# A change to a kernel

A Trainium2 kernel in Tile. Each change is traced through the code before it is run; then its result is given, and at the end why.

## The inputs

From the reference program:

~~~python
kernel_name = 'mk_seq_preln_d1_jaxref_r2_9c740d'
~~~

The reference program's inputs, by name, type and shape:

~~~text
L0_attn_x: float32 [8, 1024, 512]
L0_attn_W_DQ: float32 [512, 128]
L0_attn_W_UQ: float32 [128, 512]
L0_attn_W_QR: float32 [128, 256]
L0_attn_W_DKV: float32 [512, 128]
L0_attn_W_UK: float32 [128, 512]
L0_attn_W_UV: float32 [128, 512]
L0_attn_W_KR: float32 [512, 16]
L0_attn_W_O: float32 [512, 512]
L0_ffn_w_gate: float32 [1408, 512]
L0_ffn_w_up: float32 [1408, 512]
L0_ffn_w_down: float32 [512, 1408]
~~~

## The kernel

This version passes the check below.

~~~python
from collections import deque
from contextlib import ExitStack
import numpy as np
import concourse.bass as bass
import concourse.tile as tile
from concourse import mybir
from concourse.masks import make_identity
from concourse._compat import with_exitstack
F32 = mybir.dt.float32
U32 = mybir.dt.uint32
AF = mybir.ActivationFunctionType
ALU = mybir.AluOpType
AX = mybir.AxisListType
PSUM = bass.MemoryType.PSUM
P = 128
B, S, D = 8, 1024, 512
NH, DH, DR = 16, 32, 16
LAT = 128
FF = 1408
EPS = 1e-5
NQ = NH // 4
U = 512
NT = U // P
NDC = D // P
NFC = FF // P
BLK = 16
FCH = [(0, 512), (512, 512), (1024, 384)]
SM_SCALE = 1.0 / float(np.sqrt(np.float32(DH + DR)))
E_HI = float(np.exp(80.0 * SM_SCALE))
E_LO = float(np.exp(-80.0 * SM_SCALE))
EXP_MASK = 0x7F800000
MAGIC = 1.5 * 2.0**22
BELOW_ONE = 1.0 - 2.0**-24
@with_exitstack
def tile_mla_then_fp4_ffn(
    ctx: ExitStack,
    tc: tile.TileContext,
    x: bass.AP,
    w_dq: bass.AP,
    w_q: bass.AP,
    w_dkv: bass.AP,
    w_uk: bass.AP,
    w_uv: bass.AP,
    w_kr: bass.AP,
    w_o: bass.AP,
    w_gate: bass.AP,
    w_up: bass.AP,
    w_down: bass.AP,
    rope: bass.AP,
    fold: bass.AP,
    out: bass.AP,
):
    nc = tc.nc
    const = ctx.enter_context(tc.tile_pool(name="const", bufs=1))
    p1 = ctx.enter_context(tc.tile_pool(name="p1", bufs=1))
    p2 = ctx.enter_context(tc.tile_pool(name="p2", bufs=2))
    p3 = ctx.enter_context(tc.tile_pool(name="p3", bufs=3))
    p4 = ctx.enter_context(tc.tile_pool(name="p4", bufs=4))
    small = ctx.enter_context(tc.tile_pool(name="small", bufs=2))
    ps_sc = ctx.enter_context(tc.tile_pool(name="ps_sc", bufs=1, space=PSUM))
    ps_av = ctx.enter_context(tc.tile_pool(name="ps_av", bufs=1, space=PSUM))
    ps_t = ctx.enter_context(tc.tile_pool(name="ps_t", bufs=3, space=PSUM))
    dram = ctx.enter_context(
        tc.tile_pool(name="dram", bufs=2 * B * NT, space=bass.MemoryType.DRAM)
    )
    ET = mybir.EngineType
    ctx.enter_context(tc.manual_schedule(engines={ET.PE, ET.DVE, ET.Activation}))
    class Clock:
        pe = dve = act = 0.0
        shape = None
        soon, later = deque(), deque()
        def lay(self, q):
            cost, run, _, ready = q.popleft()
            self.dve = max(self.dve, ready) + cost
            run()
        def fill(self, until):
            while True:
                for q in (self.soon, self.later):
                    if q and max(self.dve, q[0][3]) + q[0][0] <= until and q[0][3] <= self.dve:
                        break
                else:
                    return
                self.lay(q)
        def need(self, key):
            for q in (self.soon, self.later):
                n = max((i + 1 for i, x in enumerate(q) if x[2] == key), default=0)
                for _ in range(n):
                    self.lay(q)
    clk = Clock()
    def mm(dst, par=1, **kw):
        shape = kw.get("tile_position", ()) and "rows" or dst.shape[0]
        clk.pe += 0.00168 * dst.shape[-1] / par + (0.1 if shape != clk.shape else 0.0)
        clk.shape = shape
        nc.tensor.matmul(dst, **kw)
    def on_dve(cost, ready, run):
        clk.fill(ready)
        clk.dve = max(clk.dve, ready) + cost
        run()
    def on_act(cost, run):
        clk.act = max(clk.act, clk.pe + 0.3) + cost
        run()
    def copy_out(dst, src):
        on_act(0.1 + 0.0009 * src.free_size(), lambda: nc.scalar.copy(dst, src))
    def slack(cost, run, key, soon=False, ready=0.0):
        (clk.soon if soon else clk.later).append((cost, run, key, ready))
    ident = const.tile([P, P], F32, name="ident")
    make_identity(nc, ident)
    ones = const.tile([P, DH], F32, name="ones")
    nc.vector.memset(ones, 1.0)
    neg_half = const.tile([P, 1], F32, name="neg_half")
    nc.vector.memset(neg_half, -0.5)
    wdq = const.tile([P, NDC, LAT], F32, name="wdq")
    wdkv = const.tile([P, NDC, LAT], F32, name="wdkv")
    wkr = const.tile([P, NDC, 32], F32, name="wkr")
    wqc = const.tile([P, NH, DH], F32, name="wqc")
    wqr = const.tile([P, NH, DH], F32, name="wqr")
    wuk = const.tile([P, NH, DH], F32, name="wuk")
    wuv = const.tile([P, NH * DH], F32, name="wuv")
    rope_sb = const.tile([P, S], F32, name="rope_sb")
    fold_sb = const.tile([P, 32], F32, name="fold_sb")
    wg_T = const.tile([P, NDC, FF], F32, name="wg_T")
    wu_T = const.tile([P, NDC, FF], F32, name="wu_T")
    wd_T = const.tile([P, NFC, D], F32, name="wd_T")
    def rows_of(u, t):
        b, hf = divmod(u, 2)
        r0 = hf * U + t * P
        return b, slice(r0, r0 + P)
    def load_x(u, t, pool, tag):
        b, rows = rows_of(u, t)
        xt = pool.tile([P, D], F32, tag=tag, name=f"{tag}_{u}_{t}")
        nc.sync.dma_start(out=xt, in_=x[b, rows, :])
        return xt
    xls = {(0, t): load_x(0, t, p2, "xl") for t in range(2)}
    nc.scalar.dma_start(out=wdkv, in_=w_dkv.rearrange("(c p) n -> p c n", p=P))
    nc.scalar.dma_start(out=wdq, in_=w_dq.rearrange("(c p) n -> p c n", p=P))
    nc.scalar.dma_start(out=wkr, in_=w_kr.rearrange("(c p) n -> p c n", p=P)[:, :, 32:64])
    for g in range(4):
        nc.scalar.dma_start(out=rope_sb[32 * g : 32 * g + 32, :], in_=rope[32:64, :])
        nc.scalar.dma_start(out=fold_sb[32 * g : 32 * g + 32, :], in_=fold[32:64, 32:64])
    by_head = lambda w: w.rearrange("p (h n) -> p h n", n=64)
    nc.scalar.dma_start(out=wqc, in_=by_head(w_q)[:, :, 0:32])
    nc.scalar.dma_start(out=wqr, in_=by_head(w_q)[:, :, 32:64])
    nc.scalar.dma_start(out=wuk, in_=by_head(w_uk)[:, :, 0:32])
    nc.scalar.dma_start(out=wuv, in_=w_uv)
    def bank(name):
        return ps_t.tile([P, 512], F32, tag="t", name=name)
    def turn(src, dst, n):
        pt = bank("pt").rearrange("p (n k) -> p n k", k=P)
        for i in range(n):
            nc.tensor.transpose(pt[:, i, :], src[:, i * P : (i + 1) * P], ident)
            clk.pe += 0.11
        on_act(0.56, lambda: nc.scalar.copy(dst, pt[:, 0:n, :]))
    def quantize(q, width, key):
        nb = width // BLK
        q3 = q.rearrange("p (b k) -> p b k", k=BLK)
        got = {}
        def amax():
            got["sc"] = sc = p1.tile([P, 88], F32, tag="sc", name="sc")[:, :nb]
            got["rs"] = rs = p1.tile([P, 88], F32, tag="rs", name="rs")[:, :nb]
            nc.vector.tensor_reduce(rs, q3, AX.X, ALU.max, apply_absolute_value=True)
        def scales():
            sc, rs = got["sc"], got["rs"]
            nc.vector.tensor_scalar(sc, rs, 1.0 / 6.0, None, ALU.mult)
            nc.vector.scalar_tensor_tensor(rs, sc, -4.0, rs, ALU.mult, ALU.add)
            nc.vector.scalar_tensor_tensor(rs, sc, -2.0, rs, ALU.mult, ALU.add)
            nc.vector.scalar_tensor_tensor(sc, rs, 1.0 / 6.0, sc, ALU.mult, ALU.add)
            nc.vector.tensor_scalar(sc, sc, 1e-12, None, ALU.max)
            nc.vector.reciprocal(rs, sc)
        slack(0.06 + 0.0011 * width, amax, key)
        slack(1.1 + 0.008 * nb, scales, key)
        for o in range(0, width, 512):
            step = min(512, width - o)
            part, bl = q[:, o : o + step], slice(o // BLK, (o + step) // BLK)
            nbl = step // BLK
            part3 = part.rearrange("p (b k) -> p b k", k=BLK)
            def times(which, part3=part3, bl=bl, nbl=nbl):
                by = got[which][:, bl].unsqueeze(2).to_broadcast([P, nbl, BLK])
                if which == "sc":
                    nc.vector.tensor_tensor(part3, part3, by, ALU.mult)
                else:
                    nc.vector.scalar_tensor_tensor(
                        part3, part3, BELOW_ONE, by, ALU.mult, ALU.mult
                    )
            def steps(part=part, step=step):
                got["m"] = m = p1.tile([P, 512], F32, tag="m", name="m")[:, :step]
                nc.vector.tensor_scalar(
                    m.bitcast(U32), part.bitcast(U32), EXP_MASK, None, ALU.bitwise_and
                )
                nc.vector.tensor_scalar(m, m, 1.0, MAGIC, ALU.max, ALU.mult)
            def to_grid(op, part=part):
                nc.vector.tensor_tensor(part, part, got["m"], op)
            pass_cost = 0.06 + 0.00125 * step
            slack(pass_cost, lambda f=times: f("rs"), key)
            slack(1.2 * pass_cost, steps, key)
            slack(pass_cost, lambda f=to_grid: f(ALU.add), key)
            slack(pass_cost, lambda f=to_grid: f(ALU.subtract), key)
            slack(pass_cost, lambda f=times: f("sc"), key)
    def weight_pieces():
        chunks = []
        for c in range(NFC):
            rows = slice(c * P, (c + 1) * P)
            chunks.append((w_gate[rows, :], wg_T[:, :, rows], D))
            chunks.append((w_up[rows, :], wu_T[:, :, rows], D))
        for c in range(NDC):
            rows = slice(c * P, (c + 1) * P)
            for off, width in FCH:
                f0 = off // P
                chunks.append(
                    (w_down[rows, off : off + width], wd_T[:, f0 : f0 + width // P, rows], width)
                )
        raws = {}
        def load(i):
            src, _, width = chunks[i]
            raws[i] = p2.tile([P, FF], F32, tag="h", name="wraw")[:, :width]
            nc.sync.dma_start(out=raws[i], in_=src)
            quantize(raws[i], width, ("w", i))
        def piece(i):
            _, dst, width = chunks[i]
            if i == 0:
                load(0)
                load(1)
            clk.need(("w", i))
            turn(raws.pop(i), dst, width // P)
            if i + 2 < len(chunks):
                load(i + 2)
        return [(0.5, lambda i=i: piece(i)) for i in range(len(chunks))]
    def normed(xt, key):
        got = {}
        def stats():
            st = small.tile([P, 6], F32, tag="st", name="st")
            got["mv"] = mv = small.tile([P, 2], F32, tag="mv", name="mv")
            ve = small.tile([P, 1], F32, tag="ve", name="ve")
            got["rstd"] = rstd = small.tile([P, 1], F32, tag="rstd", name="rstd")
            nc.vector.bn_stats(st, xt)
            nc.vector.bn_aggr(mv, st)
            nc.vector.tensor_scalar(ve, mv[:, 1:2], EPS, None, ALU.add)
            nc.gpsimd.tensor_tensor(rstd, ve, neg_half, ALU.pow)
        def scaled():
            nc.vector.tensor_scalar(
                xt, xt, got["mv"][:, 0:1], got["rstd"], ALU.subtract, ALU.mult
            )
        return [(0.9, stats, key), (0.5, scaled, key)]
    def begin_norms(jobs, soon=False):
        parts = [normed(*job) for job in jobs]
        for k in range(2):
            for part in parts:
                slack(*part[k], soon)
    proj = {}
    def project_pieces(u):
        hf = u % 2
        state = {}
        def fetch(*ts):
            for t in ts:
                if (u, t) not in xls:
                    xls[u, t] = load_x(u, t, p2, "xl")
        def norms(*ts):
            begin_norms([(xls[u, t], ("x", u, t)) for t in ts], True)
        def rows_turned(t):
            g, k = divmod(t, 2)
            if k == 0:
                state["xnT"] = p1.tile([P, NDC, 256], F32, tag="xnT", name=f"xnT_{u}_{g}")
            clk.need(("x", u, t))
            turn(xls.pop((u, t)), state["xnT"][:, :, k * P : (k + 1) * P], NDC)
        def latent(g, w, dst):
            cols = slice(g * 256, (g + 1) * 256)
            pp = bank("pp")
            for i in range(NDC):
                mm(
                    pp[:, :256],
                    lhsT=w[:, i, :],
                    rhs=state["xnT"][:, i, :],
                    start=(i == 0),
                    stop=(i == NDC - 1),
                )
            copy_out(dst[:, cols], pp[:, :256])
        def rotation(g):
            if g == 0:
                proj[u] = tuple(
                    pool.tile([P, U], F32, tag=tag, name=f"{tag}_{u}")
                    for pool, tag in ((p2, "cq"), (p2, "ckv"), (p3, "kr"))
                )
            pr = bank("pr")
            for i in range(NDC):
                mm(
                    pr[32 * i : 32 * i + 32, :256],
                    par=4,
                    lhsT=wkr[:, i, :],
                    rhs=state["xnT"][:, i, :],
                    start=True,
                    stop=True,
                )
            krp = p1.tile([P, 256], F32, tag="krp", name="krp")
            tab = rope_sb[:, hf * U + g * 256 : hf * U + (g + 1) * 256]
            on_dve(
                0.4, clk.pe + 0.3, lambda: nc.vector.tensor_tensor(krp, pr[:, :256], tab, ALU.mult)
            )
            state["krp"] = krp
            latent(g, wdkv, proj[u][1])
        def rotated(g):
            latent(g, wdq, proj[u][0])
            pf = bank("pf")
            for i in range(4):
                mm(
                    pf[32 * i : 32 * i + 32, :256],
                    par=4,
                    lhsT=fold_sb,
                    rhs=state["krp"],
                    start=True,
                    stop=True,
                )
            copy_out(proj[u][2][:, g * 256 : (g + 1) * 256], pf[:, :256])
        def both(*fs):
            for f in fs:
                f()
        return [
            (0.0, lambda: fetch(0, 1)),
            (0.01, lambda: norms(0, 1)),
            (0.5, lambda: rows_turned(0)),
            (0.5, lambda: both(lambda: rows_turned(1), lambda: fetch(2, 3))),
            (2.3, lambda: both(lambda: rotation(0), lambda: norms(2, 3))),
            (2.2, lambda: rotated(0)),
            (0.5, lambda: rows_turned(2)),
            (0.5, lambda: rows_turned(3)),
            (2.3, lambda: rotation(1)),
            (2.2, lambda: rotated(1)),
        ]
    values = {}
    def project_v(u):
        _, ckv, _ = proj[u]
        v = p2.tile([P, NT, NH * DH], F32, tag="v", name=f"v_{u}")
        for t in range(NT):
            pv = bank("pv")
            mm(pv, lhsT=ckv[:, t * P : (t + 1) * P], rhs=wuv, start=True, stop=True)
            copy_out(v[:, t, :], pv)
        values[u] = v
    keys, quads = {}, {}
    def quad_pieces(u, hq):
        b, hf = divmod(u, 2)
        heads = slice(4 * hq, 4 * hq + 4)
        quad = lambda w: w[:, heads, :].rearrange("p h n -> p (h n)")
        def content():
            cq, ckv, _ = proj[u]
            pk = bank("pk")
            mm(pk, lhsT=quad(wuk), rhs=ckv, start=True, stop=True)
            if hf == 0:
                kT = p4.tile([P, U], F32, tag="kT0", name=f"kT0_{u}_{hq}")
            else:
                kT = p2.tile([P, U], F32, tag="kT1", name=f"kT1_{u}_{hq}")
            copy_out(kT, pk)
            keys[u, hq] = kT
            pq = bank("pq")
            mm(pq, lhsT=quad(wqc), rhs=cq, start=True, stop=True)
            qc = p2.tile([P, U], F32, tag="qc", name=f"qc_{u}_{hq}")
            copy_out(qc, pq)
            quads[u, hq] = [qc]
        def rotary():
            cq, _, _ = proj[u]
            pr = bank("pqr")
            mm(pr, lhsT=quad(wqr), rhs=cq, start=True, stop=True)
            qr = p2.tile([P, U], F32, tag="qr", name=f"qr_{u}_{hq}")
            tab = rope_sb[:, hf * U : (hf + 1) * U]
            on_dve(0.7, clk.pe + 0.3, lambda: nc.vector.tensor_tensor(qr, pr, tab, ALU.mult))
            quads[u, hq].append(qr)
        return content, rotary
    pending, closing, silus = deque(), deque(), deque()
    def flush(n):
        while len(pending) > n:
            pending.popleft()()
    FIRST = 4
    live = {}
    def claim(name, key):
        if len(live) == 3:
            old = next(k for k, done in live.items() if done)
            clk.need(old)
            del live[old]
        live[key] = False
        return p3.tile([P, 4, 512], F32, tag="pT", name=name)
    def score_step(u, hq, j, qc, qr, acc, aT):
        b, hf = divmod(u, 2)
        first_q = max(0, j - 4 * hf)
        off = first_q * P
        wide = 2 * (U - off)
        uk = 2 * b + j // 4
        blk = slice((j % 4) * P, (j % 4 + 1) * P)
        sc = ps_sc.tile([P, 4, 512], F32, tag="sc", name="sc_ps")
        clk.pe = max(clk.pe, score_step.free)
        for keys_T, q_T, begin in ((keys[uk, hq], qc, True), (proj[uk][2], qr, False)):
            for i in range(4):
                rows = slice(32 * i, 32 * i + 32)
                mm(
                    sc[:, i, off:],
                    par=4,
                    lhsT=keys_T[rows, blk],
                    rhs=q_T[rows, off:],
                    start=begin,
                    stop=not begin,
                    tile_position=(32 * i, 0),
                )
        key = ("sum", u, hq, j)
        pT = claim("pT", key)
        halves = [slice(0, 2), slice(2, 4)]
        done = []
        for k, half in enumerate(halves):
            part = pT[:, half, off:]
            on_act(
                0.18 + 0.00083 * wide,
                lambda: nc.scalar.activation(
                    part, sc[:, 2 * k : 2 * k + 2, off:], AF.Exp, scale=SM_SCALE
                ),
            )
            done.append(clk.act)
        score_step.free = clk.act + 0.1
        while silus:
            silus.popleft()()
        for half, ready in zip(halves, done):
            part = pT[:, half, off:]
            on_dve(
                0.1 + 0.00062 * wide,
                ready,
                lambda: nc.vector.tensor_scalar(part, part, E_HI, E_LO, ALU.min, ALU.max),
            )
            if j >= 4 * hf:
                diag = pT[:, half, off : off + P]
                nc.gpsimd.affine_select(
                    out=diag,
                    in_=diag,
                    pattern=[[0, 2], [1, P]],
                    compare_op=ALU.is_ge,
                    fill=0.0,
                    base=0,
                    channel_multiplier=-1,
                )
        ready = clk.dve + (0.7 if j >= 4 * hf else 0.1)
        last = j == 4 * hf + 3
        summed = u >= FIRST
        if j == 0:
            acc.append(pT)
        elif summed:
            for half in halves:
                whole, part = acc[0][:, half, off:], pT[:, half, off:]
                slack(
                    0.08 + 0.00125 * wide,
                    lambda a=whole, b=part: nc.vector.tensor_tensor(a, a, b, ALU.add),
                    key,
                    True,
                    ready,
                )
        def weigh():
            v = values[uk]
            if j == 0:
                acc.append(ps_av.tile([P, U], F32, tag="num", name="num"))
                if not summed:
                    acc.append(bank("den"))
            clk.pe = max(clk.pe, ready)
            for dst in acc[1:]:
                for i in range(4):
                    h = 4 * hq + i
                    mm(
                        dst[32 * i : 32 * i + 32, off:],
                        par=4,
                        lhsT=v[:, j % 4, h * DH : (h + 1) * DH] if dst is acc[1] else ones,
                        rhs=pT[:, i, off:],
                        start=(j == 0),
                        stop=last,
                        skip_group_check=True,
                    )
            live[key] = j > 0 or not summed
            if last:
                copy_out(aT, acc[1])
                if summed:
                    closing.append(divide)
                else:
                    normalise(acc[2])
        def divide():
            clk.need(key)
            clk.pe = max(clk.pe, clk.dve)
            den = bank("den")
            for i in range(4):
                mm(
                    den[32 * i : 32 * i + 32, :],
                    par=4,
                    lhsT=ones,
                    rhs=acc[0][:, i, :],
                    start=True,
                    stop=True,
                )
            del live["sum", u, hq, 0]
            normalise(den)
        def normalise(den):
            clk.need("normal")
            rc = p1.tile([P, U], F32, tag="rc", name="rc")
            one = p1.tile([P, U // 32], F32, tag="one", name="one")
            blocks = lambda x: x.rearrange("p (b k) -> p b k", k=32)
            wide_one = one.unsqueeze(2).to_broadcast([P, U // 32, 32])
            on_dve(0.65, clk.pe + 0.3, lambda: nc.vector.transpose(rc, den))
            slack(0.2, lambda: nc.vector.reciprocal(one, blocks(rc)[:, :, 0]), "normal", True)
            slack(0.65, lambda: nc.vector.transpose(blocks(rc), wide_one), "normal", True)
            slack(0.7, lambda: nc.vector.tensor_tensor(aT, aT, rc, ALU.mult), "normal", True)
        pending.append(weigh)
    score_step.free = 0.0
    fillers, urgent = deque(), deque()
    def attention(u):
        hf = u % 2
        nj = 4 * hf + 4
        widths = [U - max(0, j - 4 * hf) * P for j in range(nj)]
        widths = [w + 192 for w in widths]
        whole, spent = NQ * sum(widths), 0
        total, gone = sum(c for c, _ in fillers), 0.0
        aTs = []
        for hq in range(NQ):
            qc, qr = quads.pop((u, hq))
            acc = []
            aT = p4.tile([P, U], F32, tag="aT", name=f"aT_{u}_{hq}")
            aTs.append(aT)
            ahead = deque(quad_pieces(u, hq + 1) if hq + 1 < NQ else ())
            for j in range(nj):
                score_step(u, hq, j, qc, qr, acc, aT)
                flush(1)
                if urgent and j == 2:
                    fetch_wo()
                if ahead and j >= nj - 3:
                    ahead.popleft()()
                spent += widths[j]
                while fillers and (gone + fillers[0][0] / 2) * whole < total * spent:
                    c, run = fillers.popleft()
                    run()
                    gone += c
                if hq == 0 and j == 0:
                    project_v(u)
                if closing and j == 1:
                    closing.popleft()()
                while urgent and j == 2:
                    urgent.popleft()()
        return aTs
    mids, outs = {}, {}
    def fetch_wo():
        outs["wo"] = claim("wo", "wo")
        nc.sync.dma_start(out=outs["wo"], in_=w_o.rearrange("(c p) n -> p c n", p=P))
    def out_proj(u, t, aTs):
        wo = outs["wo"]
        if t == 0:
            outs[u, 0] = load_x(u, 0, p3, "xo")
            clk.need("normal")
        if t + 1 < NT:
            outs[u, t + 1] = load_x(u, t + 1, p3, "xo")
        xt = outs.pop((u, t))
        po = bank("po")
        for i in range(NQ):
            mm(
                po,
                lhsT=aTs[i][:, t * P : (t + 1) * P],
                rhs=wo[:, i, :],
                start=(i == 0),
                stop=(i == NQ - 1),
            )
        on_dve(0.7, clk.pe + 0.3, lambda: nc.vector.tensor_tensor(xt, po, xt, ALU.add))
        mid = dram.tile([P, D], F32, tag="mid", name=f"mid_{u}_{t}")
        nc.sync.dma_start(out=mid, in_=xt)
        mids[u, t] = mid
        if t == NT - 1:
            del live["wo"]
    tiles = [(u, t) for u in range(2 * B) for t in range(NT)]
    ys, hs, ends = {}, {}, {}
    def fetch(n):
        ys[n] = p2.tile([P, D], F32, tag="y", name=f"y_{n}")
        nc.sync.dma_start(out=ys[n], in_=mids[tiles[n]])
    def begin(n):
        begin_norms([(ys[n], ("y", n))])
        quantize(ys[n], D, ("y", n))
    def hidden(n, w, off, width):
        pg = bank("pg")[:, :width]
        for i in range(NDC):
            mm(
                pg,
                lhsT=ys[n][:, i, :],
                rhs=w[:, i, off : off + width],
                start=(i == 0),
                stop=(i == NDC - 1),
            )
        return pg
    def turned(n):
        clk.need(("y", n))
        yT = p1.tile([P, NDC, P], F32, tag="yT", name="yT")
        turn(ys[n], yT, NDC)
        ys[n] = yT
        hs[n] = p2.tile([P, FF], F32, tag="h", name="h")
    def gate(n, k):
        off, width = FCH[k]
        copy_out(hs[n][:, off : off + width], hidden(n, wg_T, off, width))
        if k == 2:
            silus.append(
                lambda: on_act(4.0, lambda: nc.scalar.activation(hs[n], hs[n], AF.Silu))
            )
    def up(n, k):
        while silus:
            silus.popleft()()
        off, width = FCH[k]
        h = hs[n][:, off : off + width]
        pg = hidden(n, wu_T, off, width)
        on_dve(
            0.1 + 0.00115 * width,
            max(clk.pe + 0.3, clk.act),
            lambda: nc.vector.tensor_tensor(h, pg, h, ALU.mult),
        )
        if k == 2:
            ys.pop(n)
            quantize(hs[n], FF, ("h", n))
    hTs = {}
    def hidden_turned(n, k):
        if k == 0:
            clk.need(("h", n))
            hTs[n] = p1.tile([P, NFC, P], F32, tag="hT", name="hT")
            ends[n] = p3.tile([P, D], F32, tag="xo", name=f"xr_{n}")
            nc.sync.dma_start(out=ends[n], in_=mids.pop(tiles[n]))
        off, width = FCH[k]
        f0, c = off // P, width // P
        turn(hs[n][:, off : off + width], hTs[n][:, f0 : f0 + c, :], c)
    def down(n):
        hT = hTs[n]
        pd = bank("pd")
        for i in range(NFC):
            mm(pd, lhsT=hT[:, i, :], rhs=wd_T[:, i, :], start=(i == 0), stop=(i == NFC - 1))
            if i == 3:
                hidden_turned(n, 2)
                hs.pop(n)
            if i == 7 and n + 2 < len(tiles):
                turned(n + 2)
        hTs.pop(n)
        xt = ends.pop(n)
        on_dve(0.7, clk.pe + 0.3, lambda: nc.vector.tensor_tensor(xt, pd, xt, ALU.add))
        u, t = tiles[n]
        b, rows = rows_of(u, t)
        nc.sync.dma_start(out=out[b, rows, :], in_=xt)
    def ffn_pieces():
        last = len(tiles) - 1
        yield 0.0, 0, lambda: fetch(0)
        yield 0.0, 0, lambda: begin(0)
        yield 0.5, 0, lambda: turned(0)
        for n in range(last + 1):
            for k in range(3):
                yield (3.4, 3.4, 2.6)[k], n, lambda n=n, k=k: gate(n, k)
                if k < 2 and n < last:
                    yield 0.0, n + 1, lambda n=n, f=(fetch, begin)[k]: f(n + 1)
            if n > 0:
                yield 0.5, n, lambda n=n: hidden_turned(n - 1, 0)
            yield 3.4, n, lambda n=n: up(n, 0)
            if n > 0:
                yield 0.5, n, lambda n=n: hidden_turned(n - 1, 1)
            yield 3.4, n, lambda n=n: up(n, 1)
            yield 2.6, n, lambda n=n: up(n, 2)
            if n > 0:
                yield 10.3, min(n + 1, last), lambda n=n: down(n - 1)
            else:
                yield 0.5, 1, lambda: turned(1)
        for k in range(2):
            yield 0.5, last, lambda k=k: hidden_turned(last, k)
        yield 9.8, last, lambda: down(last)
    ffn = deque(ffn_pieces())
    n_units = 2 * B
    def merged(own, other):
        own, other = deque(own), deque(other)
        whole = [max(1e-9, sum(c for c, _ in x)) for x in (own, other)]
        gone = [0.0, 0.0]
        while own or other:
            k = 0 if own and (not other or gone[0] * whole[1] <= gone[1] * whole[0]) else 1
            c, run = (own, other)[k].popleft()
            gone[k] += c
            yield c, run
    weight_work = deque(weight_pieces())
    n_weights = len(weight_work)
    for _, run in project_pieces(0):
        run()
    for run in quad_pieces(0, 0):
        run()
    for u in range(n_units):
        if u > 0:
            urgent.extend(lambda t=t, aTs=aTs: out_proj(u - 1, t, aTs) for t in range(NT))
        own = []
        if u + 1 < n_units:
            own.extend(project_pieces(u + 1))
            content, rotary = quad_pieces(u + 1, 0)
            own.extend([(1.7, content), (0.9, rotary)])
        take = []
        if u < FIRST:
            upto = n_weights * (5, 18, 23, 36)[u] // 36
            while weight_work and n_weights - len(weight_work) < upto:
                take.append(weight_work.popleft())
        else:
            left = sum((13, 5)[v % 2 == 0] for v in range(u, n_units))
            within = sum(c for c, n, _ in ffn if n < len(tiles) - NT)
            budget = within * (13, 5)[u % 2 == 0] / left
            while ffn and budget > 0 and ffn[0][1] < NT * u:
                c, _, run = ffn.popleft()
                budget -= c
                take.append((c, run))
        fillers.extend(merged(own, take))
        aTs = attention(u)
        while fillers:
            fillers.popleft()[1]()
    flush(0)
    while closing:
        closing.popleft()()
    fetch_wo()
    for t in range(NT):
        out_proj(n_units - 1, t, aTs)
        for _ in range(4):
            if ffn and ffn[0][1] < len(tiles) - NT:
                ffn.popleft()[2]()
    while ffn:
        ffn.popleft()[2]()
def _rope_table():
    f = np.float32
    inv = f(10000.0) ** (-np.arange(0, DR, 2, dtype=f) / f(DR))
    ang = np.arange(S, dtype=f)[:, None] * inv.astype(f)
    cos, sin = np.cos(ang).T, np.sin(ang).T
    table = np.ones((2, 64, S), f)
    table[:, 32:48] = np.repeat(cos, 2, axis=0)
    table[:, 48:64:2] = -sin
    table[:, 49:64:2] = sin
    return np.ascontiguousarray(table.reshape(P, S))
def _fold():
    m = np.zeros((P, P), np.float32)
    for h in (32, 96):
        for i in range(DR):
            for r in (0, DR):
                for c in (0, DR):
                    m[h + r + i, h + c + i] = 1.0
    return m
def _swapped(w):
    r, n = w.shape
    return w.reshape(r, n // 2, 2)[:, :, ::-1].reshape(r, n)
def kernel(**inputs):
    import concourse.bacc as _bacc
    from concourse.bass_utils import run_bass_kernel_spmd as _run
    a = {k: np.asarray(v) for k, v in inputs.items()}
    w_qr, w_kr = a["L0_attn_W_QR"], a["L0_attn_W_KR"]
    heads = lambda w, d: w.reshape(LAT, NH, d)
    w_q = np.concatenate(
        [heads(a["L0_attn_W_UQ"], DH), heads(w_qr, DR), heads(_swapped(w_qr), DR)], axis=2
    ).reshape(LAT, NH * 64)
    uk = heads(a["L0_attn_W_UK"], DH)
    w_uk = np.concatenate([uk, np.zeros_like(uk)], axis=2).reshape(LAT, NH * 64)
    one = np.concatenate([np.zeros((D, 32), w_kr.dtype), w_kr, _swapped(w_kr)], axis=1)
    w_kr2 = np.concatenate([one, one], axis=1)
    given = [
        ("x", a["L0_attn_x"]),
        ("w_dq", a["L0_attn_W_DQ"]),
        ("w_q", w_q),
        ("w_dkv", a["L0_attn_W_DKV"]),
        ("w_uk", w_uk),
        ("w_uv", a["L0_attn_W_UV"]),
        ("w_kr", w_kr2),
        ("w_o", a["L0_attn_W_O"]),
        ("w_gate", a["L0_ffn_w_gate"]),
        ("w_up", a["L0_ffn_w_up"]),
        ("w_down", a["L0_ffn_w_down"]),
        ("rope", _rope_table()),
        ("fold", _fold()),
    ]
    nc = _bacc.Bacc("TRN2", target_bir_lowering=False, num_devices=1)
    arrays, args = {}, []
    for name, v in given:
        v = np.ascontiguousarray(v)
        arrays[f"in_{name}_dram"] = v
        args.append(
            nc.dram_tensor(
                f"in_{name}_dram", v.shape, mybir.dt.from_np(v.dtype), kind="ExternalInput"
            ).ap()
        )
    args.append(nc.dram_tensor("out_0_dram", (B, S, D), F32, kind="ExternalOutput").ap())
    with tile.TileContext(nc) as tc:
        tile_mla_then_fp4_ffn(tc, *args)
    r = _run(nc, [arrays], core_ids=[0])
    return r.results[0]["out_0_dram"]
~~~

## The check

Each version is built for the chip and then run in the instruction-level simulator with its race detector on. The run must end, and the outputs must be finite and agree with the reference within bounds. A version can fail by a data race, a semaphore race, a deadlock, NaN or inf, wrong values, a read of memory that it has not written, or a refusal by the build. The simulator fills memory that was never written with NaN and refuses most reads of bytes that still belong to an earlier tile. Tile gives a tile its slot at its first write; tiles of one tag take their slots in the order in which the code first writes them, while other ready work may be reordered; a deadlock over slots is found when the kernel is built. The race detector takes semaphore waits and drains, with what follows from them, as order. Queue order serves between TensorE's matmuls and transposes, except in the row-tile case below; on another engine it does not order a compute instruction's write after an earlier compute instruction's read, whatever the distance. It also counts as data races, when nothing orders them, two engines on one PSUM bank and 32-partition quadrant, reads included; two matmuls from different row tiles of one tiling mode into one bank and quadrant; and two Pool instructions in which different Q7 cores both read or both write the same 16 partitions, the cores being counted from each operand's start partition. A wait on an engine's compute instruction covers its earlier compute instructions. Most reads of SBUF or PSUM bytes last written under another tensor's name are refused, padding included.

## Change 1, to the kernel above

~~~diff
--- before.py
+++ after.py
@@ -313,8 +313,8 @@
             for f in fs:
                 f()
         return [
-            (0.0, lambda: fetch(0, 1)),
-            (0.01, lambda: norms(0, 1)),
+            (1.0, lambda: fetch(0, 1)),
+            (1.5, lambda: norms(0, 1)),
             (0.5, lambda: rows_turned(0)),
             (0.5, lambda: both(lambda: rows_turned(1), lambda: fetch(2, 3))),
             (2.3, lambda: both(lambda: rotation(0), lambda: norms(2, 3))),
~~~

### Trace

1. The diff has one hunk, in the list returned by `project_pieces`. The weight of `fetch(0, 1)` goes from 0.0 to 1.0, and that of `norms(0, 1)` from 0.01 to 1.5. No shape, operand, semaphore, bank or tag is edited. The numbers feed `merged` and the pacing loop in `attention`, so they move code order. The tags that can be touched are "xl", "st", "mv", "ve", "rstd", "xnT", and PSUM tag "t".

2. Unit 0 first trip: `for _, run in project_pieces(0): run()` drops the weight, so the prologue is identical.

3. Merge by hand. Before, with `gone[0] * whole[1] <= gone[1] * whole[0]`, fetch ran at 0 <= 0, norms ran at 0 <= 0, and then the other list began. Now fetch makes `gone[0]` 1.0, and other pieces run until their share catches up. Norms then follows, and about 1.5 own units' worth of share passes before `rows_turned(0)`. The order inside each list is unchanged, since both are popleft queues.

4. Could an own piece meet missing data? `rows_turned(0)` reads `xls[u, 0]` set by fetch and calls `clk.need(("x", u, t))`. Norms still precedes it. `quad_pieces(u + 1, 0)` stays last, and all fillers are drained after `attention(u)`, so `proj` and `quads` exist for the next unit.

5. "xl" has 2 slots. Unit u+1 loads tiles 0 and 1, turns them, and loads 2 and 3 after both pops. The next unit fetches after the drain. Every last read stands earlier in PE order than the new load's consumers, so a later fetch only helps.

6. Could FFN work reach a tile before `mids` holds it? `take` needs tag < 4u, and unit u-1's mids are written at hq 0, j = 2. The budgets 5 and 13 spread 60 tiles over units 4 to 15. Even units take about 2.8 tiles and odd ones 7.2, so unit 4 starts at tile 0 with 12 tiles ready. Unit 13 goes from about 43 to 50 with 48 ready at its start. Unit 15 starts near 53 and needs tile 56 some three tiles later, well after j = 2. The new weights sit only in the own list, and `budget` does not include them.

7. PSUM tag "t" has 3 banks. For u < 4, `den` is held across a quad, while weight and projection pieces take one bank at a time and evacuate it at once. For u >= 4, `down` holds `pd` while `turn` uses one more. No piece is split by the merge, so the number of open banks stays within three.

8. "h" in weight units: `load(i + 2)` follows `turn(raws.pop(i))`, so the order over 2 slots is the same. `claim` depends on score steps, `flush` and `wo`, not on filler position. The "m", "sc" and "rs" users of `quantize` all go through the `later` queue in order.

9. "mv" and "rstd" have 2 slots. Soon holds stats x0, stats x1, scaled x0, scaled x1, while later holds stats y, scaled y. If stats y is laid and scaled y is not, stats x1 would need a third mv while its release sits later on the manually ordered DVE. That would be a slot deadlock. Can it arise? `fill` prefers soon, and `need(("x", u, 0))` lays both x stats.

10. The converse case has both x stats laid, scaled x0 not laid, and then `need(("y", n))` laying stats y. `fill` alone cannot do this, since scaled x0 costs 0.5 against 0.9 and soon is tried first. Only the need in `turned` can do it. Both cases turn on the simulated clock.

11. How wide is the window? Stats y and scaled y are adjacent in later. After stats is laid, the next idle 0.5 closes the gap unless an x norm arrives first with 0.9 available. `turned` lays both together. `norms(2, 3)` already ran mid-FFN in the passing order, and now `norms(0, 1)` does too, in twelve units. The full clock for units 4 to 15 is too long to carry by hand. The printed lines leave the case possible but narrow.

12. Races: the moved instructions are tile accesses, and Tile derives their waits from the new order. The arithmetic of each row is independent of it, so values hold. The riskiest new access is `bn_aggr(mv, st)` for x1 beside a pending y norm. Adjacency in later and soon's priority make a collision unlikely without excluding it. The forecast is a pass, with slot deadlock the remaining hazard.

Verdict before the run: it passes the check (chance of passing: 77 in 100).

### Result

The version deadlocked.

~~~text
DeadlockException: Deadlock detected!
Tile xo_3_3_4574 (needed by I-4575, InstDMACopy from kernel.py::131) is waiting for a slot of tag 'xo' of pool 'p3' (bufs=3); all of that tag's slots are held by xo_3_0_4545, xo_3_1_4547, xo_3_2_4563.
Tile xl_5_2_4541 (needed by I-4542, InstDMACopy from kernel.py::131) is waiting for a slot of tag 'xl' of pool 'p2' (bufs=2); all of that tag's slots are held by xl_5_0_4345, xl_5_1_4347.
Tile y_3_5021 (needed by I-5022, InstDMACopy from kernel.py::566) is waiting for a slot of tag 'y' of pool 'p2' (bufs=2); all of that tag's slots are held by y_1_4390, y_2_4690.
Tile mv_4474 (needed by I-4478, InstBNStatsAggregate from kernel.py::235) is waiting for a slot of tag 'mv' (without tag= or offset=, a tile's tag is its name) of pool 'small' (bufs=2); all of that tag's slots are held by mv_4456, mv_4466.
If the tiles on a line above must be live at the same time, raise bufs= for their tag or give some of them another tag.
  line 771, in kernel: with tile.TileContext(nc) as tc:
~~~

## Trying a fix

Step 9 found this: "mv" has two slots. mv_4456, likely y_1's, and mv_4466 hold both while I-4478 needs mv_4474. These last two fit the adjacent stats of xl_5_0 and xl_5_1; the scaling that frees a slot stands later on DVE. `rstd` too is held until the scaling, so the patch gives both a third slot.

~~~diff
--- before.py
+++ after.py
@@ -57,5 +57,5 @@
     p3 = ctx.enter_context(tc.tile_pool(name="p3", bufs=3))
     p4 = ctx.enter_context(tc.tile_pool(name="p4", bufs=4))
-    small = ctx.enter_context(tc.tile_pool(name="small", bufs=2))
+    small = ctx.enter_context(tc.tile_pool(name="small", bufs=3))
     ps_sc = ctx.enter_context(tc.tile_pool(name="ps_sc", bufs=1, space=PSUM))
     ps_av = ctx.enter_context(tc.tile_pool(name="ps_av", bufs=1, space=PSUM))
@@ -229,9 +229,9 @@
         def stats():
             st = small.tile([P, 6], F32, tag="st", name="st")
-            got["mv"] = mv = small.tile([P, 2], F32, tag="mv", name="mv")
-            ve = small.tile([P, 1], F32, tag="ve", name="ve")
-            got["rstd"] = rstd = small.tile([P, 1], F32, tag="rstd", name="rstd")
+            got["mv"] = mv = small.tile([P, 4], F32, tag="mv", name="mv")
+            ve = mv[:, 2:3]
+            got["rstd"] = rstd = mv[:, 3:4]
             nc.vector.bn_stats(st, xt)
-            nc.vector.bn_aggr(mv, st)
+            nc.vector.bn_aggr(mv[:, 0:2], st)
             nc.vector.tensor_scalar(ve, mv[:, 1:2], EPS, None, ALU.add)
             nc.gpsimd.tensor_tensor(rstd, ve, neg_half, ALU.pow)
~~~

The FIFO `soon` leaves at most two x norms open, and `later` at most one y norm, so three slots suffice. Packing `ve` and `rstd` into disjoint columns of `mv` offsets the third slot: six 32-byte slots replace eight in a nearly full SBUF. Values do not change. The remaining risk is another deadlock or PSUM shortage hidden by this one, but the tag order of "xl", "y" and "t" recounts cleanly. Chance of passing: 88 in 100.

The patched version passed the check.

The run confirms that the build ends and the values agree; it was not run on a chip. It does not show which job held which `mv`, nor test the third slot and the packing apart. The patch cures the fault and keeps both new weights. It gives `st` a third slot it need not have, and keeps `ve` allocated until `scaled`.

## Why change 1 failed

A pool tag has only `bufs` slots, and on a manually ordered engine a release that stands behind the waiting write cannot come first. Here `soon` can hold two norms open and `later` one, against `bufs=2`. Before the change the weights 0.0 and 0.01 ran `norms(0, 1)` ahead of that unit's FFN pieces. `norms(2, 3)` already ran among them, and there only timing kept the count at two.

On a chip. The build stops while the instructions are being ordered, so no program exists and nothing reaches a chip.

The trace in hindsight. Step 9 named the fault: "stats x1 would need a third mv while its release sits later on the manually ordered DVE". Steps 11 and 12 then discounted it as "possible but narrow" and "unlikely", with no clock carried through any unit.

Step 11 held that the next idle 0.5 closes the gap unless an x norm arrives first with 0.9 available. That exception is too narrow. A `need` on an x or `"sum"` key lays the `soon` jobs ahead of it, x stats among them, with no idle time at all. From unit 4 on `soon` also holds the score adds, of cost up to 0.08 + 0.00125 * 1024 = 1.36, so a y `stats` of 0.9 can be laid while an x pair already waits behind such an add. Step 3 showed that fetch at 1.0 lets other pieces precede `norms(0, 1)`; from unit 4 `begin` can be among them. Carrying the first FFN unit, `attention(4)`, would have tested the collision.

Step 11 also miscounts: x norms meet FFN work in units 4 to 14, eleven units, since `u + 1 < n_units` excludes unit 15. Step 1's list of tags that can be touched is too short: `merged` and the pacing loop also move the weight and FFN pieces, whose tags include "h", "y" and "yT". The patched version passes with both weights kept, so they exposed the shortage of slots and were not themselves wrong.

To carry over. When a change of filler weights shifts when jobs enter two queues that share a slot tag on a manually ordered engine, count the most jobs that can be open across both queues against `bufs`. If only timing keeps that count within `bufs`, treat the deadlock as live until the clock of the affected unit has been worked through.
